# A change to a kernel

A Trainium2 kernel in raw Bass. Each change is traced through the code before it is run; then its result is given, and at the end why.

## The inputs

From the reference program:

~~~python
kernel_name = 'mk_adaln_ffn_d4_seqx_r8_4fa4eb'
~~~

The reference program's inputs, by name, type and shape:

~~~text
x: float32 [64, 32, 512]
cond_128: float32 [64, 128]
fside_S_0: float32 [32]
L0_cond_weight: float32 [32, 8, 9]
L0_cond_c_weight: float32 [32, 128]
L0_ffn_W_org: float32 [512, 512]
L0_ffn_lora_down: float32 [8, 512, 64]
L0_ffn_lora_up: float32 [8, 64, 512]
L0_ffn_lora_keys: float32 [8, 128]
L0_ffn_Wq: float32 [128, 512]
L1_cond_W0: float32 [128, 128]
L1_cond_b0: float32 [128]
L1_cond_W1: float32 [128, 128]
L1_cond_b1: float32 [128]
L1_cond_W2: float32 [128, 8]
L1_cond_b2: float32 [8]
L1_cond_weight: float32 [8, 32, 32, 1]
L1_cond_bias_k: float32 [8, 32]
L1_ffn_A_w: float32 [512, 512]
L1_ffn_B_w: float32 [512, 512]
L1_ffn_Wq_w: float32 [16, 512]
L1_ffn_keys: float32 [64, 16]
L2_cond_weight: float32 [32, 8, 9]
L2_cond_c_weight: float32 [32, 128]
L2_ffn_W: float32 [512, 512]
L2_ffn_b: float32 [512]
L2_ffn_A: float32 [512, 32]
L2_ffn_Bmat: float32 [32, 512]
L2_ffn_LiMEs: float32 [8, 32]
L3_cond_W0: float32 [128, 128]
L3_cond_b0: float32 [128]
L3_cond_W1: float32 [128, 128]
L3_cond_b1: float32 [128]
L3_cond_W2: float32 [128, 8]
L3_cond_b2: float32 [8]
L3_cond_weight: float32 [8, 32, 32, 1]
L3_cond_bias_k: float32 [8, 32]
L3_ffn_W: float32 [512, 512]
L3_ffn_bias: float32 [512]
L3_ffn_A: float32 [16, 16, 512]
L3_ffn_Bf: float32 [16, 512, 16]
L3_ffn_coeffs: float32 [16]
L3_ffn_scales: float32 [16]
~~~

## The kernel

This version passes the check below. Parts that the changes do not touch are left out, as marked.

~~~python
from contextlib import ExitStack
import concourse.bass as bass
from concourse import mybir
ALU = mybir.AluOpType
ACT = mybir.ActivationFunctionType
AX = mybir.AxisListType
F32 = mybir.dt.float32
F32R = mybir.dt.float32r
P = 128
B, S, D = 64, 32, 512
R, M = 4, 128
TB = P // S
NT = B // TB
G = 4
NG = NT // G
GB = G * TB
E0 = 8
K1 = 8
E1, RANK1 = 64, 8
Z2, E2 = 32, 8
ZS = 3 * Z2
SLICES = ZS + 2 * E2
EPS = 1e-6
WARM_UP = 8
TAKEN = -3.0e38
def columns(*sizes):
    starts = [0]
    for n in sizes:
        starts.append(starts[-1] + n)
    return starts
# ... lines 31 to 34 left out
def build(nc, t_in, out, scratch, scratch_agg, scratch_bias):
    ctx = ExitStack()
    with ctx:
        def sb(name, shape, dt=F32):
            return ctx.enter_context(nc.sbuf_tensor(name, shape, dt))
        def sem(name):
            return ctx.enter_context(nc.semaphore(name))
        WA_at = -(-nc.sbuf_base // 32) * 32
        WA = [[sb(f"wa{j}_{h}", [P, 4, D], F32R) for h in ("hi", "lo")] for j in range(3)]
        WB_at = -(-nc.sbuf_base // 32) * 32
        WB = [[sb(f"wb{j}_{h}", [P, 4, D], F32R) for h in ("hi", "lo")] for j in range(2)]
        worg, lora_dn, lora_up = WA
        w2, w3 = WA[0], WA[1]
        a1, b1 = WB
        ST_at = -(-nc.sbuf_base // 32) * 32
        ST = [sb(f"st_{h}", [P, G, D], F32R) for h in ("hi", "lo")]
        def over(name, shape, at, room_at, room, dt=F32):
            size = 4
            for n in shape[1:]:
                size *= n
            assert at + size <= room
            return nc.alloc_sbuf_tensor_at(name, shape, dt, offset=room_at + at)
        def over_wb(name, shape, at):
            return over(name, shape, at, WB_at, 4 * 4 * D * 4)
        def over_st(name, shape, at):
            return over(name, shape, at, ST_at, 2 * G * D * 4)
        def over_up(name, shape, at, dt=F32):
            return over(name, shape, WA_ROOM + at, WA_at, 3 * WA_ROOM // 2, dt)
        KB = 1024
        WA_ROOM = 2 * 2 * 4 * D * 4
# ... lines 65 to 78 left out
        bmat = over_st("bmat", [ZS + 2, D], 12 * KB)
# ... lines 80 to 90 left out
        F = sb("F", [P, G, D])
        Y = [sb(f"y_{h}", [P, R, G * P], F32R) for h in ("hi", "lo")]
        xf_at = -(-nc.sbuf_base // 32) * 32
        xf = sb("xf", [P, G, TB, M])
        ZP = over("zp_r", [ZS + 2, G * P], 0, xf_at, G * D * 4, F32R)
        BM = over("bmat_r", [ZS + 2, D], 2 * KB, xf_at, G * D * 4, F32R)
        XH = [sb(f"xhat_{h}", [P, 2, TB, M + 2], F32R) for h in ("hi", "lo")]
        conv_w = [[sb(f"conv{j}_{h}", [P, 3, P], F32R) for h in ("hi", "lo")] for j in range(2)]
        MX = sb("mix", [P, G, P])
# ... lines 100 to 110 left out
        SLW = [sb(f"slice_{h}", [P, R, SLICES], F32R) for h in ("hi", "lo")]
# ... lines 112 to 135 left out
        pb = [ctx.enter_context(nc.psum_tensor(f"bank{i}", [P, D], F32)) for i in range(8)]
        NAMES = """cst_in setup_in setup2_in kernels_in conv0_in conv2_in org_in dn_in up_in x_in stage_in w2s_in
            agg_stored agg_in out_done spill_done b3_in
            ones_set border_set kq1_zero conv_w_hi conv_w_lo ctx_ps ctx_ready
            tables_ps kq0_sb kq1_hi kq1_lo alt_sb slice_w_hi slice_w_lo bias3_added gelu_table
            hid_ps hid_sb att_ps att_max att_exp att_inv att_ready attT_ps attT_sb
            bias_ps bias_sb bias_stored bias_in agg_ps agg_sb org_lo raw_hi raw_lo
            xh_hi xh_lo y_ps y_f yt_ps y_hi y_lo ysum_done
            sc0_ps sc0_max sc0_exp sc0_inv coef_p coef_ps coef_sb h_ps h_f h_hi h_lo ff_ps x_new rows_sb
            stage_hi stage_lo mx_ready
            sct_ps sct_sb sc1_ps sc1_sb top_a took_a top_b took_b top_neg gate_exp gate_sum gate_ready
            z_ps zg_f zt_ps zt_hi zt_lo
            sl_ps sl_sb z2_sb anc_ps anc_sb anc_max anc_all anc_eps anc_inv
            lg_step lg_exp lg_sig w_ready wT_ps wT_sb pm_ps zp_ready zp_hi zp_lo ones2_set bm_hi bm_m bm_ready delta_ps delta_new
            e3_ready b3_ready w3_ps w3_f w3_hi w3_lo""".split()
        s = {n: sem(n) for n in NAMES}
        xf_in = [sem(f"xf_in{t}") for t in range(G)]
        block = ctx.enter_context(nc.Block())
        def upto(layer, i, t):
            return G * i + (layer * NT + t + 1)
        def mix_bank(i):
            return 4 + i if i else 0
        def alone(eng):
            eng.wait_ge(s["cst_in"], 16)
        def x_tile(i, t):
            return x[:, bass.ds(i * G + t, 1), :].rearrange("p a n -> p (a n)")
        def conv_view(v):
            return v.rearrange("p (b r o) -> p r b o", b=TB, r=R)
        def y_view(v, t):
            return v[:, :, t * P:(t + 1) * P].rearrange("p r (b o) -> p r b o", b=TB)
        @block.sync
        def _(sp):
# ... lines 168 to 187 left out
            def next_xhat(i):
                for t in range(G):
                    sp.wait_ge(s["xh_lo"], upto(0, i, t))
                    sp.dma_start(xf[:, t], xh_dram[bass.ds(i * G + (G + t), 1)].rearrange("a p b m -> (a p) b m")).then_inc(xf_in[t], 16)
            def stage1_in(i, first=False):
                if first:
                    sp.wait_ge(s["conv_w_lo"], 2)
                else:
                    sp.wait_ge(s["stage_lo"], 2 * i)
                for j, w in enumerate((a1_dram, b1_dram)):
                    sp.dma_start(stage[:, j], w[:, bass.ds(i, 1), :].rearrange("p a n -> p (a n)")).then_inc(s["stage_in"], 16)
# ... lines 199 to 255 left out
        def _(act):
# ... lines 257 to 261 left out
            def conv_w_hi(j):
                copy(conv_w[j][0][:, :, :].rearrange("p a n -> p (a n)"), stage[:, j, 0:3 * P], ACT.Copy).then_inc(s["conv_w_hi"], 1)
            def xhat_hi(layer, i, t):
                act.wait_ge(xf_in[t], 16 * i + 16 * (layer // 2 * NG + 1))
                copy(XH[0][:, t % 2, :, 1:M + 1], xf[:, t], ACT.Copy).then_inc(s["xh_hi"], 1)
            def conv_y_hi(layer, i, t):
                act.wait_ge(s["yt_ps"], upto(layer // 2, i, t))
                copy(y_view(Y[0], t), conv_view(pb[4 + t][:, :]), ACT.Copy).then_inc(s["y_hi"], 1)
            def gelu(k):
                for j in range(2):
                    act.wait_ge(s["hid_ps"], 2 * k + 2)
                    copy(hid[:, j, k, :], pb[6][:, (2 * k + j) * B:(2 * k + j + 1) * B], ACT.Gelu,
                         bias=cst[:, C_MB + 2 * j + k:C_MB + 2 * j + k + 1]).then_inc(s["hid_sb"], 1)
            def raw_hi(j, raw, c):
                copy(WA[j][0][:, c], raw[:, c, :], ACT.Copy).then_inc(s["raw_hi"], 1)
            def exp0(i):
                act.wait_ge(s["sc0_max"], i + 1)
                copy(sc_e[:, :], pb[0][0:GB, 0:E0], ACT.Exp, bias=sc_nm[:, 0:1], accum_out=sc_s[:, 0:1]).then_inc(s["sc0_exp"], 1)
                act.wait_ge(s["coef_ps"], i + 1)
                copy(coef[:, :, :], pb[1][:, 0:4 * GB].rearrange("p (c b) -> p c b", c=4), ACT.Copy).then_inc(s["coef_sb"], 1)
            def h_hi(i):
                for c in range(4):
                    act.wait_ge(s["h_f"], 4 * i + (c + 1))
                    copy(ST[0][:, c], F[:, c], ACT.Copy).then_inc(s["h_hi"], 1)
            def stage_hi(dst, i, slot):
                copy(dst[:, bass.ds(i, 1), :].rearrange("p a n -> p (a n)"), stage[:, slot], ACT.Copy).then_inc(s["stage_hi"], 1)
            def stage1_hi(i):
                act.wait_ge(s["stage_in"], 32 * i + 32)
                stage_hi(a1[0], i, 0)
                stage_hi(b1[0], i, 1)
# ... lines 292 to 342 left out
            def conv_layer(layer, i):
                for t in range(2):
                    xhat_hi(layer, i, t)
                for t in range(2, G):
                    act.wait_ge(s["y_ps"], upto(layer, i, t - 2))
                    xhat_hi(layer, i, t)
                for t in range(G):
                    conv_y_hi(layer, i, t)
# ... lines 351 to 355 left out
            def row_copy(layer, i, t):
                act.wait_ge(s["y_ps"], upto(layer, i, t) - G)
                if layer == 1:
                    act.wait_ge(s["xh_lo"], NT)
                    act.wait_ge(s["x_new"], upto(0, i, t))
                else:
                    act.wait_ge(s["delta_new"], G * i + (t + 1))
                rows = xf[:, t].rearrange("p b m -> p (b m)") if layer == 1 else rows3[:, t]
                copy(rows, x_tile(i, t), ACT.Copy).then_inc(s["rows_sb"], 1)
            def mix_y_hi(layer, i, t):
                act.wait_ge(s["y_f"], upto(layer, i, t))
                copy(Y[0][:, :, t * P:(t + 1) * P], F[:, t].rearrange("p (r n) -> p r n", r=R), ACT.Copy).then_inc(s["y_hi"], 1)
# ... lines 368 to 384 left out
            with act.Fori(0, NG) as i:
                conv_layer(2, i)
                act.wait_ge(s["sl_ps"], i + 1)
                copy(sl_ring[ZS:SLICES, :].rearrange("p (j two) -> p j two", two=2),
                     pb[0][ZS:SLICES, :].rearrange("p (j two) -> p j two", two=2)[:, :, 1:2].broadcast_to((2 * E2, G * P // 2, 2)),
                     ACT.Identity, bias=cst[ZS:SLICES, C_SB:C_SB + 1]).then_inc(s["sl_sb"], 1)
            act.wait_ge(s["b3_in"], 80)
            act.wait_ge(s["y_ps"], 3 * NT)
            copy(BM[:, :], bmat[:, :], ACT.Copy).then_inc(s["bm_hi"], 1)
            act.wait_ge(s["lg_step"], 4)
            copy(lg[:, 3], lg[:, 2], ACT.Exp).then_inc(s["lg_exp"], 1)
            act.wait_ge(s["lg_step"], 8)
            copy(lg[:, 6], lg[:, 5], ACT.Exp, scale=-2.0).then_inc(s["lg_sig"], 1)
            def mix_w_sb(i):
                act.wait_ge(s["wT_ps"], i + 1)
                copy(w2T[:, i], pb[mix_bank(i)][0:E2, :], ACT.Copy).then_inc(s["wT_sb"], 1)
            def zp_hi(i):
                act.wait_ge(s["zp_ready"], i + 1)
                copy(ZP[0:ZS, :], zp[:, i], ACT.Copy).then_inc(s["zp_hi"], 1)
            def w3_hi(c):
                act.wait_ge(s["w3_f"], c + 1)
                copy(w3[0][:, c], w3_raw[:, c], ACT.Copy).then_inc(s["w3_hi"], 1)
            mix_w_sb(0)
            w3_hi(0)
            w3_hi(1)
            zp_hi(0)
            mix_w_sb(1)
            w3_hi(2)
            row_copy(3, 0, 0)
            row_copy(3, 0, 1)
            w3_hi(3)
            mix_w_sb(2)
            mix_w_sb(3)
            row_copy(3, 0, 2)
            row_copy(3, 0, 3)
            for t in range(G):
                mix_y_hi(3, 0, t)
            with act.Fori(1, NG) as i:
                act.wait_ge(s["delta_ps"], G * i)
                act.wait_ge(s["zp_ready"], NG)
                copy(ZP[0:ZS, :], zp[:, bass.ds(i, 1), :].rearrange("p a n -> p (a n)"), ACT.Copy).then_inc(s["zp_hi"], 1)
                for t in range(G):
                    row_copy(3, i, t)
# ... lines 428 to 430 left out
        def _(pool):
            def lo(dst, v, hi):
                return nc.gpsimd.tensor_tensor(dst, v, hi.bitcast(F32), ALU.subtract)
            def conv_w_lo(j):
                pool.wait_ge(s["conv_w_hi"], j + 1)
                lo(conv_w[j][1][:, :, :].rearrange("p a n -> p (a n)"), stage[:, j, 0:3 * P],
                   conv_w[j][0][:, :, :].rearrange("p a n -> p (a n)")).then_inc(s["conv_w_lo"], 1)
            def xhat_lo(layer, i, t):
                pool.wait_ge(s["xh_hi"], upto(layer // 2, i, t))
                lo(XH[1][:, t % 2, :, 1:M + 1], xf[:, t], XH[0][:, t % 2, :, 1:M + 1]).then_inc(s["xh_lo"], 1)
            def raw_lo(j, raw, c):
                pool.wait_ge(s["raw_hi"], 4 * j + c + 1)
                lo(WA[j][1][:, c], raw[:, c, :], WA[j][0][:, c]).then_inc(s["raw_lo"], 1)
            def h_lo(i):
                for c in range(4):
                    pool.wait_ge(s["h_hi"], 4 * i + (c + 1))
                    lo(ST[1][:, c], F[:, c], ST[0][:, c]).then_inc(s["h_lo"], 1)
            def stage_lo(w, i, slot, n):
                pool.wait_ge(s["stage_hi"], n)
                lo(w[1][:, bass.ds(i, 1), :].rearrange("p a n -> p (a n)"), stage[:, slot],
                   w[0][:, bass.ds(i, 1), :].rearrange("p a n -> p (a n)")).then_inc(s["stage_lo"], 1)
            pool.wait_ge(s["xh_lo"], 2)
            for t in range(2, G):
                xhat_lo(0, 0, t)
# ... lines 455 to 468 left out
            def mixing(layer, i):
                pool.wait_ge(s["y_ps"], upto(layer, i, G - 1) - G)
                nc.gpsimd.tensor_tensor(
                    MX[:, :, :].rearrange("p t (b o) -> p t b o", b=TB),
                    agg[:, bass.ds(i * G, G), :].unsqueeze(2).broadcast_to((P, G, TB, S)),
                    cst[:, C_BLK:C_BLK + TB].unsqueeze(1).unsqueeze(3).broadcast_to((P, G, TB, S)), ALU.mult).then_inc(s["mx_ready"], 1)
            pool.wait_ge(s["agg_in"], 16)
            with pool.Fori(0, NG) as i:
                mixing(1, i)
                stage_lo(w2, i, 0, i + (2 * NG + 1))
            with pool.Fori(0, NG) as i:
                for t in range(G):
                    xhat_lo(2, i, t)
            pool.wait_ge(s["anc_max"], 2)
            nc.gpsimd.partition_all_reduce(amax_all[:, :], amax[:, :], P, bass.bass_isa.ReduceOp.max).then_inc(s["anc_all"], 1)
            def add_bias(i):
                for t in range(G):
                    pool.wait_ge(s["rows_sb"], upto(1, i, t))
                    nc.gpsimd.tensor_tensor(x_tile(i, t), x_tile(i, t), bias3[:, :], ALU.add).then_inc(s["bias3_added"], 1)
            pool.wait_ge(s["agg_in"], 32)
            mixing(3, 0)
            for c in range(4):
                pool.wait_ge(s["w3_hi"], c + 1)
                lo(w3[1][:, c], w3_raw[:, c], w3[0][:, c]).then_inc(s["w3_lo"], 1)
            pool.wait_ge(s["b3_in"], 80)
            add_bias(0)
            with pool.Fori(1, NG) as i:
# ... lines 496 to 498 left out
        def _(dve):
            tt, stt, ts = nc.vector.tensor_tensor, nc.vector.scalar_tensor_tensor, nc.vector.tensor_scalar
            nc.vector.memset(ones[:, :], 1.0).then_inc(s["ones_set"], 1)
            for w in KQ1:
                nc.vector.memset(w[:, :, :].bitcast(F32), 0.0).then_inc(s["kq1_zero"], 1)
            for h in range(2):
                nc.vector.memset(XH[h][:, :, :, 0:M + 2:M + 1].bitcast(F32), 0.0).then_inc(s["border_set"], 1)
            def conv_y(layer, i, t):
                dve.wait_ge(s["y_ps"], upto(layer, i, t))
                tt(F[:, t].rearrange("p (b m) -> p b m", b=TB), pb[t][:, :].rearrange("p (b m) -> p b m", b=TB),
                   ctx_b[:, layer // 2, bass.ds(i * GB + t * TB, TB)].unsqueeze(2).broadcast_to((P, TB, M)),
                   ALU.add).then_inc(s["y_f"], 1)
            def conv_y_lo(layer, i, t):
                dve.wait_ge(s["y_hi"], upto(layer, i, t))
                tt(y_view(Y[1], t), conv_view(pb[4 + t][:, :]), y_view(Y[0], t).bitcast(F32), ALU.subtract).then_inc(s["y_lo"], 1)
            def sum_rows(t):
                nc.vector.reduce_sum(ysum[:, :, t * TB:(t + 1) * TB], conv_view(pb[4 + t][:, :]), AX.X).then_inc(s["ysum_done"], 1)
            def add_to_x(layer, i, t, scale=None):
                dve.wait_ge(s["ff_ps"], upto(layer, i, t))
                if layer == 3:
                    dve.wait_ge(s["bias3_added"], G * i + (t + 1))
                xt = x_tile(i, t)
                if scale:
                    stt(xt, pb[4 + t][:, :], scale, xt, ALU.mult, ALU.add).then_inc(s["x_new"], 1)
                else:
                    tt(xt, pb[4 + t][:, :], xt, ALU.add).then_inc(s["x_new"], 1)
            def softmax0(i):
                dve.wait_ge(s["sc0_ps"], i + 1)
                nc.vector.reduce_max(sc_nm[:, :], pb[0][0:GB, 0:E0], AX.X, negate=True).then_inc(s["sc0_max"], 1)
                dve.wait_ge(s["sc0_exp"], i + 1)
                nc.vector.reciprocal(sc_r[:, :], sc_s[:, :]).then_inc(s["sc0_inv"], 1)
                dve.wait_ge(s["sc0_inv"], i + 1)
                ts(sc_p[:, :, :], sc_e[:, :].unsqueeze(2).broadcast_to((GB, E0, 64)), sc_r[:, 0:1], None, ALU.mult).then_inc(s["coef_p"], 1)
            def experts0(i):
                dve.wait_ge(s["coef_sb"], i + 1)
                for c in range(4):
                    dve.wait_ge(s["h_ps"], 4 * i + (c + 1))
                    tt(F[:, c].rearrange("p (b o) -> p b o", b=GB), pb[(c + 2) % 4][:, :].rearrange("p (b o) -> p b o", b=GB),
                       coef[:, c, :].unsqueeze(2).broadcast_to((P, GB, S)), ALU.mult).then_inc(s["h_f"], 1)
                dve.wait_ge(s["x_in"], 16 * NG)
                for t in range(G):
                    add_to_x(0, i, t)
            dve.wait_ge(s["conv_w_hi"], 1)
            tt(conv_w[0][1][:, :, :].rearrange("p a n -> p (a n)"), stage[:, 0, 0:3 * P],
               conv_w[0][0][:, :, :].rearrange("p a n -> p (a n)").bitcast(F32), ALU.subtract).then_inc(s["conv_w_lo"], 1)
            for t in range(2):
                dve.wait_ge(s["xh_hi"], t + 1)
# ... lines 546 to 594 left out
            def mix_y(layer, i, t):
                dve.wait_ge(s["y_ps"], upto(layer, i, t))
                tt(F[:, t].rearrange("p (r n) -> p r n", r=R), pb[t][:, :].rearrange("p (r n) -> p r n", r=R),
                   y_bias[:, bass.ds((i * G + t) * P, P)].unsqueeze(1).broadcast_to((P, R, P)), ALU.add).then_inc(s["y_f"], 1)
            def mix_y_lo(layer, i, t):
                dve.wait_ge(s["y_hi"], upto(layer, i, t))
                tt(Y[1][:, :, t * P:(t + 1) * P], F[:, t].rearrange("p (r n) -> p r n", r=R),
                   Y[0][:, :, t * P:(t + 1) * P].bitcast(F32), ALU.subtract).then_inc(s["y_lo"], 1)
            dve.wait_ge(s["bias_in"], 16)
            with dve.Fori(0, NG) as i:
                group_no = dve.snap(i + 1)
                tile_no = [dve.snap(G * i + (t + 1)) for t in range(G)]
                def zt_lo(t):
                    dve.wait_ge(s["zt_hi"], tile_no[t])
                    tt(ST[1][:, t], pb[t][:, :], ST[0][:, t].bitcast(F32), ALU.subtract).then_inc(s["zt_lo"], 1)
                mix_y(1, i, 0)
                for t in range(1, G):
# ... lines 612 to 614 left out
                dve.wait_ge(s["sc1_ps"], group_no)
                nc.vector.tensor_copy(sc1[:, :, :], pb[1][:, :].rearrange("p (t e) -> p t e", t=G)[:, :, 0:E1]).then_inc(s["sc1_sb"], 1)
                alone(dve)
                dve.wait_ge(s["sc1_sb"], group_no)
                for t in range(G):
                    nc.vector.max(top[:, t, 0], sc1[:, t]).then_inc(s["top_a"], 1)
                dve.wait_ge(s["top_a"], tile_no[G - 1])
                ts(g_nm[:, :].unsqueeze(2), top[:, :, 0, 0:1], -1.0, None, ALU.mult).then_inc(s["top_neg"], 1)
                for t in range(G):
                    nc.vector.match_replace(g1[:, t], top[:, t, 0], sc1[:, t], TAKEN).then_inc(s["took_a"], 1)
                alone(dve)
                dve.wait_ge(s["took_a"], tile_no[G - 1])
                for t in range(G):
                    nc.vector.max(top[:, t, 1], g1[:, t]).then_inc(s["top_b"], 1)
                alone(dve)
                dve.wait_ge(s["top_b"], tile_no[G - 1])
                for t in range(G):
                    nc.vector.match_replace(g2[:, t], top[:, t, 1], g1[:, t], TAKEN).then_inc(s["took_b"], 1)
                dve.wait_ge(s["took_b"], tile_no[G - 1])
                for t in range(G):
# ... lines 635 to 637 left out
                dve.wait_ge(s["gate_sum"], tile_no[G - 1])
                nc.vector.reciprocal(g_r[:, :], g_s[:, :]).then_inc(s["gate_ready"], 1)
                dve.wait_ge(s["gate_ready"], group_no)
                for t in range(G):
                    if t == G - 1:
                        zt_lo(0)
                    dve.wait_ge(s["z_ps"], tile_no[t])
                    stt(F[:, t].rearrange("p (e r) -> p e r", e=E1), pb[4 + t][:, :].rearrange("p (e r) -> p e r", e=E1),
                        g_r[:, t:t + 1], gate[:, t].unsqueeze(2).broadcast_to((P, E1, RANK1)), ALU.mult, ALU.mult)\
                        .then_inc(s["zg_f"], 1)
                for t in range(1, G):
                    zt_lo(t)
                for t in range(G):
                    add_to_x(1, i, t, scale=2.0)
            def split_bmat():
                dve.wait_ge(s["bm_hi"], 1)
                tt(BM[2 * Z2:ZS, :], bmat[2 * Z2:ZS, :], BM[2 * Z2:ZS, :].bitcast(F32), ALU.subtract).then_inc(s["bm_ready"], 1)
                ts(bmat_t[ZS:ZS + 2, :], BM[ZS:ZS + 2, :].bitcast(F32), cst[ZS:ZS + 2, C_LO:C_LO + 1], None, ALU.mult).then_inc(s["bm_m"], 1)
                nc.vector.memset(ZP[ZS:ZS + 2, :].bitcast(F32), 1.0).then_inc(s["ones2_set"], 1)
                dve.wait_ge(s["bm_m"], 1)
                stt(BM[ZS:ZS + 2, :], bmat[ZS:ZS + 2, :], cst[ZS:ZS + 2, C_LO + 1:C_LO + 2], bmat_t[ZS:ZS + 2, :], ALU.mult, ALU.add)\
                    .then_inc(s["bm_ready"], 1)
            def conv2_y(i, last=False):
                conv_y(2, i, 0)
                conv_y(2, i, 1)
                conv_y(2, i, 2)
                conv_y_lo(2, i, 0)
                conv_y(2, i, 3)
                for t in range(1, G):
                    conv_y_lo(2, i, t)
                add_to_x(2, i, 0)
                dve.wait_ge(s["sl_ps"], i + 1)
                ts(z2[:, bass.ds(i * (G * P), G * P)], pb[0][0:ZS, :], 1.0, None, ALU.mult).then_inc(s["z2_sb"], 1)
                if last:
                    split_bmat()
                add_to_x(2, i, 1)
                dve.wait_ge(s["anc_ps"], i + 1)
                nc.vector.tensor_copy(anc[:, bass.ds(i * G, G), :], pb[1][:, 0:G * 2 * E2].rearrange("p (t e) -> p t e", t=G))\
                    .then_inc(s["anc_sb"], 1)
            with dve.Fori(0, NG - 1) as i:
                conv2_y(i)
                add_to_x(2, i, 2)
                add_to_x(2, i, 3)
            dve.wait_ge(s["b3_in"], 80)
            dve.wait_ge(s["e3_ready"], 1)
            for c in range(2):
                ts(b3_scaled[:, c], b3_raw[:, c], e3w[:, c:c + 1], None, ALU.mult).then_inc(s["b3_ready"], 1)
            conv2_y(NG - 1, last=True)
            dve.wait_ge(s["anc_sb"], NG)
            for h in range(2):
                nc.vector.tensor_reduce(amax[:, h:h + 1], anc[:, :, h * E2:(h + 1) * E2], AX.XY, ALU.max,
                                        apply_absolute_value=True).then_inc(s["anc_max"], 1)
            add_to_x(2, NG - 1, 2)
            dve.wait_ge(s["anc_all"], 1)
            ts(ascale[:, :], amax_all[:, :], EPS, 2.0, ALU.max, ALU.mult).then_inc(s["anc_eps"], 1)
            dve.wait_ge(s["anc_eps"], 1)
            nc.vector.reciprocal(arecip[:, :], ascale[:, :]).then_inc(s["anc_inv"], 1)
            dve.wait_ge(s["anc_inv"], 1)
            step = [0]
            def then(ins):
                step[0] += 1
                ins.then_inc(s["lg_step"], 1)
                dve.wait_ge(s["lg_step"], step[0])
            def per_tile(v):
                return v.unsqueeze(2).broadcast_to((P, NT, E2))
            then(ts(lg[:, 0], anc[:, :, 0:E2], arecip[:, 0:1], None, ALU.mult))
            then(stt(lg[:, 1], anc[:, :, E2:2 * E2], arecip[:, 1:2], lg[:, 0], ALU.mult, ALU.add))
            then(nc.vector.reduce_max(lgs[:, 0], lg[:, 1], AX.X))
            then(tt(lg[:, 2], lg[:, 1], per_tile(lgs[:, 0]), ALU.subtract))
            dve.wait_ge(s["lg_exp"], 1)
            then(nc.vector.reduce_sum(lgs[:, 1], lg[:, 3], AX.X))
            then(nc.vector.reciprocal(lgs[:, 2], lgs[:, 1]))
            then(tt(lg[:, 4], lg[:, 3], per_tile(lgs[:, 2]), ALU.mult))
            for n in range(NT):
                last = nc.vector.max(ltop[:, n], lg[:, 4, n])
            last.then_inc(s["w_ready"], 1)
            dve.wait_ge(s["w_ready"], 1)
            then(tt(lg[:, 5], lg[:, 4], ltop[:, :, 1:2].broadcast_to((P, NT, E2)), ALU.subtract))
            add_to_x(2, NG - 1, 3)
            dve.wait_ge(s["lg_sig"], 1)
            then(ts(lg[:, 5], lg[:, 6], 1.0, None, ALU.add))
            then(nc.vector.reciprocal(lg[:, 6], lg[:, 5]))
# ... lines 720 to 722 left out
            then(nc.vector.reciprocal(lgs[:, 3], lgs[:, 2]))
            tt(lg[:, 0], lg[:, 7], per_tile(lgs[:, 3]), ALU.mult).then_inc(s["w_ready"], 1)
            def scale_z(i):
                dve.wait_ge(s["pm_ps"], i + 1)
                stt(zp[:, i], pb[mix_bank(i)][0:ZS, :], 0.5, z2[:, i * G * P:(i + 1) * G * P], ALU.mult, ALU.mult).then_inc(s["zp_ready"], 1)
            def zp_lo(i):
                dve.wait_ge(s["zp_hi"], i + 1)
                zp_i = zp[Z2:2 * Z2, bass.ds(i, 1), :].rearrange("p a n -> p (a n)")
                tt(ZP[Z2:2 * Z2, :], zp_i, ZP[Z2:2 * Z2, :].bitcast(F32), ALU.subtract).then_inc(s["zp_lo"], 1)
            def add_delta(i, t):
                dve.wait_ge(s["delta_ps"], G * i + (t + 1))
                xt = x_tile(i, t)
                tt(xt, pb[t][:, :], xt, ALU.add).then_inc(s["delta_new"], 1)
            def w3_sum(c):
                dve.wait_ge(s["w3_ps"], c + 1)
                tt(w3_raw[:, c], pb[4 + c][:, :], w3_raw[:, c], ALU.add).then_inc(s["w3_f"], 1)
            w3_sum(0)
            w3_sum(1)
            scale_z(0)
            zp_lo(0)
            w3_sum(2)
            add_delta(0, 0)
            w3_sum(3)
            for t in range(1, G):
                add_delta(0, t)
            dve.wait_ge(s["bias_in"], 32)
            mix_y(3, 0, 0)
            mix_y(3, 0, 1)
            mix_y_lo(3, 0, 0)
            scale_z(1)
            mix_y(3, 0, 2)
            mix_y_lo(3, 0, 1)
            scale_z(2)
# ... lines 756 to 778 left out
        def _(pe):
            mm = nc.tensor.matmul
            def mm3(out, lh, ll, rh, rl, first, last):
                mm(out, lh, rh, start=first, stop=False, skip_group_check=True)
                mm(out, lh, rl, start=False, stop=False, skip_group_check=True)
                return mm(out, ll, rh, start=False, stop=last, skip_group_check=True)
            def conv(layer, i, t):
                pe.wait_ge(s["xh_hi"], upto(layer // 2, i, t))
                pe.wait_ge(s["xh_lo"], upto(layer // 2, i, t))
                wh, wl = conv_w[layer // 2]
                for d in range(3):
                    last = mm3(pb[t][:, :].rearrange("p (b m) -> p b m", b=TB), wh[:, d, :], wl[:, d, :],
                               XH[0][:, t % 2, :, d:d + M], XH[1][:, t % 2, :, d:d + M], d == 0, d == 2)
                last.then_inc(s["y_ps"], 1)
            def turn(layer, i, t):
                pe.wait_ge(s["y_f"], upto(layer, i, t))
                for n in range(4):
                    last = nc.tensor.transpose(pb[4 + t][:, n * P:(n + 1) * P], F[:, t, n * P:(n + 1) * P], ident)
                last.then_inc(s["yt_ps"], 1)
            def bank_read(layer, i, t):
                pe.wait_ge(s["x_new"], upto(layer, i, t) - G)
            def from_y(layer, i, t, w, last_group=True, phases=range(R)):
                pe.wait_ge(s["y_hi"], upto(layer, i, t))
                pe.wait_ge(s["y_lo"], upto(layer, i, t))
                if layer == 0:
                    pe.wait_ge(s["ysum_done"], upto(layer, i, t))
                for r in phases:
                    last = mm3(pb[4 + t][:, :], Y[0][:, r, t * P:(t + 1) * P], Y[1][:, r, t * P:(t + 1) * P],
                               w[0][:, r, :], w[1][:, r, :], r == 0, last_group and r == R - 1)
                return last
            def scores0(i):
                pe.wait_ge(s["ysum_done"], upto(0, i, G - 1))
                for r in range(R):
                    last = mm(pb[0][0:GB, 0:E0], ysum[:, r, :], kq0[:, r, :], start=(r == 0), stop=(r == R - 1), skip_group_check=True)
                last.then_inc(s["sc0_ps"], 1)
            def coefficients0(i):
                pe.wait_ge(s["coef_p"], i + 1)
                for c in range(4):
                    last = mm(pb[1][:, c * GB:(c + 1) * GB], sc_p[:, 2 * c:2 * c + 2].rearrange("p e k -> p (e k)"),
                              cst[0:GB, 0:GB], start=(c == 0), stop=True, skip_group_check=True)
                last.then_inc(s["coef_ps"], 1)
            def h0(i):
                for c in range(4):
                    if c == 3:
                        pe.wait_ge(s["coef_sb"], i + 1)
                    for r in range(R):
                        last = mm3(pb[(c + 2) % 4][:, :], lora_dn[0][:, r, c * P:(c + 1) * P], lora_dn[1][:, r, c * P:(c + 1) * P],
                                   Y[0][:, r, :], Y[1][:, r, :], r == 0, r == R - 1)
                    last.then_inc(s["h_ps"], 1)
            def up0(i):
                for c in range(4):
                    pe.wait_ge(s["h_hi"], 4 * i + (c + 1))
                    pe.wait_ge(s["h_lo"], 4 * i + (c + 1))
                    for t in range(G):
                        last = mm3(pb[4 + t][:, :], ST[0][:, c, t * P:(t + 1) * P], ST[1][:, c, t * P:(t + 1) * P],
                                   lora_up[0][:, c, :], lora_up[1][:, c, :], False, c == 3)
                        if c == 3:
                            last.then_inc(s["ff_ps"], 1)
# ... lines 837 to 845 left out
            def hidden(k):
                for j in range(2):
                    w = S_MW + (2 * j + k) * P
                    mm(pb[6][:, (2 * k + j) * B:(2 * k + j + 1) * B], setup[:, w:w + P], condT if k == 0 else hid[:, j, 0, :],
                       start=(j == 0), stop=True, skip_group_check=True).then_inc(s["hid_ps"], 1)
            hidden(0)
            def tables(part):
                for r in range(R):
                    if part == 0:
                        last = mm(pb[5][:, r * E0:(r + 1) * E0], setup[:, S_WQ0 + r * M:S_WQ0 + (r + 1) * M], cst[:, C_KEYS0:C_KEYS0 + E0],
                                  start=(r == 0), stop=True, skip_group_check=True)
                    elif part == 1:
                        last = mm(pb[5][:, 32 + r * E2:32 + (r + 1) * E2], setup32[:, T_A2T + r * M:T_A2T + (r + 1) * M],
                                  setup32[:, T_LIMEST:T_LIMEST + E2], start=False, stop=True, skip_group_check=True)
                    else:
                        last = mm(pb[5][:, 64 + r * E1:64 + (r + 1) * E1], setup32[0:16, T_WQ1 + r * M:T_WQ1 + (r + 1) * M],
                                  setup32[0:16, T_KEYS1:T_KEYS1 + E1], start=False, stop=True, skip_group_check=True)
                last.then_inc(s["tables_ps"], 1)
# ... lines 864 to 901 left out
            def mix_kernels(j):
                for h in range(2):
                    mm(pb[2 * j + h][0:B, :], attT[:, j, :], kernels[:, j, h * D:(h + 1) * D], start=True, stop=True)\
                        .then_inc(s["agg_ps"], 1)
# ... lines 906 to 939 left out
            def mix(layer, i, t):
                pe.wait_ge(s["mx_ready"], i + (layer // 2 * NG + 1))
                pe.wait_ge(s["rows_sb"], upto(layer // 2, i, t))
                for r in range(R):
                    rows = xf[:, t, r, :] if layer == 1 else rows3[:, t, r * M:(r + 1) * M]
                    last = mm(pb[t][:, r * P:(r + 1) * P], rows, MX[:, t], start=True, stop=True)
                last.then_inc(s["y_ps"], 1)
            def turn_z(i, t):
                pe.wait_ge(s["zg_f"], G * i + (t + 1))
                for c in range(4):
                    last = nc.tensor.transpose(pb[t][:, c * P:(c + 1) * P], F[:, t, c * P:(c + 1) * P], ident)
                last.then_inc(s["zt_ps"], 1)
            pe.wait_ge(s["stage_lo"], 2 * NG)
            with pe.Fori(0, NG) as i:
                for t in range(G):
                    mix(1, i, t)
                bank_read(1, i, 0)
                from_y(1, i, 0, a1).then_inc(s["z_ps"], 1)
                bank_read(1, i, G - 1)
                from_y(1, i, 1, a1, phases=range(1))
# ... lines 960 to 969 left out
                last.then_inc(s["sc1_ps"], 1)
                from_y(1, i, 1, a1, phases=range(2, R)).then_inc(s["z_ps"], 1)
                from_y(1, i, 2, a1).then_inc(s["z_ps"], 1)
                from_y(1, i, 3, a1, phases=range(R - 1))
                turn_z(i, 0)
                from_y(1, i, 3, a1, phases=range(R - 1, R)).then_inc(s["z_ps"], 1)
                turn_z(i, 1)
                turn_z(i, 2)
                for t in range(G):
# ... lines 979 to 982 left out
                    for c in range(4):
                        last = mm3(pb[4 + t][:, :], ST[0][:, t, c * P:(c + 1) * P], ST[1][:, t, c * P:(c + 1) * P],
                                   b1[0][:, c, :], b1[1][:, c, :], c == 0, c == 3)
                    last.then_inc(s["ff_ps"], 1)
            pe.wait_ge(s["stage_lo"], 3 * NG)
            pe.wait_ge(s["slice_w_lo"], 1)
            pe.wait_ge(s["conv_w_lo"], 2)
            with pe.Fori(0, NG) as i:
                conv(2, i, 0)
                pe.wait_ge(s["x_new"], upto(2, i, 2) - G)
                conv(2, i, 1)
                bank_read(2, i, 0)
# ... lines 995 to 999 left out
                bank_read(2, i, 2)
                turn(2, i, 2)
                from_y(2, i, 0, w2, phases=range(2))
                bank_read(2, i, 3)
                turn(2, i, 3)
                from_y(2, i, 0, w2, phases=range(2, R)).then_inc(s["ff_ps"], 1)
                from_y(2, i, 1, w2, phases=range(1))
                pe.wait_ge(s["y_hi"], upto(2, i, G - 1))
                pe.wait_ge(s["y_lo"], upto(2, i, G - 1))
                for r in range(R):
                    last = mm3(pb[0][0:SLICES, :], SLW[0][:, r, :], SLW[1][:, r, :], Y[0][:, r, :], Y[1][:, r, :], r == 0, r == R - 1)
                last.then_inc(s["sl_ps"], 1)
                from_y(2, i, 1, w2, phases=range(1, R)).then_inc(s["ff_ps"], 1)
                pe.wait_ge(s["sl_sb"], i + 1)
                pe.wait_ge(s["z2_sb"], i + 1)
                for t in range(G):
                    last = mm(pb[1][:, t * 2 * E2:(t + 1) * 2 * E2], sl_ring[ZS:SLICES, t * P:(t + 1) * P], cst[ZS:SLICES, ZS:SLICES],
                              start=(t == 0), stop=True, skip_group_check=True)
                last.then_inc(s["anc_ps"], 1)
                from_y(2, i, 2, w2).then_inc(s["ff_ps"], 1)
                from_y(2, i, 3, w2).then_inc(s["ff_ps"], 1)
            pe.wait_ge(s["b3_ready"], 2)
            def merge_w3(c, k):
                return mm(pb[4 + c][:, :], a3_raw[:, k, c * M:(c + 1) * M], b3_scaled[:, k, :], start=(k == 0), stop=(k == 1))
            for c in range(3):
                pe.wait_ge(s["x_new"], 3 * NT - G + c + 1)
                merge_w3(c, 0)
                merge_w3(c, 1).then_inc(s["w3_ps"], 1)
            pe.wait_ge(s["x_new"], 3 * NT)
            merge_w3(3, 0)
            pe.wait_ge(s["w_ready"], 2)
            def turn_w(i):
                for t in range(G):
                    last = nc.tensor.transpose(pb[mix_bank(i)][0:E2, t * P:(t + 1) * P], lg[:, 0, G * i + t], ident)
                last.then_inc(s["wT_ps"], 1)
            def mix_limes(i):
                pe.wait_ge(s["wT_sb"], i + 1)
                mm(pb[mix_bank(i)][0:ZS, :], cst[0:E2, C_LIMES:C_LIMES + ZS], w2T[:, i, :], start=True, stop=True).then_inc(s["pm_ps"], 1)
            def deltas(i):
                pe.wait_ge(s["zp_hi"], i + 1)
                pe.wait_ge(s["zp_lo"], i + 1)
                for t in range(G):
                    mm(pb[t][:, :], ZP[:, t * P:(t + 1) * P], BM[:, :], start=True, stop=True).then_inc(s["delta_ps"], 1)
            turn_w(0)
            merge_w3(3, 1).then_inc(s["w3_ps"], 1)
            mix_limes(0)
            pe.wait_ge(s["w3_f"], 2)
            turn_w(1)
            pe.wait_ge(s["bm_ready"], 2)
            pe.wait_ge(s["ones2_set"], 1)
            deltas(0)
            pe.wait_ge(s["w3_f"], 3)
            turn_w(2)
            mix_limes(1)
            def apply_w3(i, t):
                from_y(3, i, t, w3).then_inc(s["ff_ps"], 1)
            mix(3, 0, 0)
            pe.wait_ge(s["w3_f"], 4)
            turn_w(3)
            mix(3, 0, 1)
            mix_limes(2)
            mix_limes(3)
            mix(3, 0, 2)
            mix(3, 0, 3)
            pe.wait_ge(s["w3_lo"], 4)
            apply_w3(0, 0)
            with pe.Fori(1, NG) as i:
                pe.wait_ge(s["zp_ready"], 2)
                bank_read(3, i - 1, G - 1)
                apply_w3(i - 1, 1)
                pe.wait_ge(s["y_f"], upto(3, i - 1, G - 1))
                deltas(i)
                pe.wait_ge(s["zp_ready"], NG)
                apply_w3(i - 1, 2)
                mix(3, i, 0)
# ... lines 1075 to 1083 left out
def kernel(**inputs):
# ... lines 1085 to 1087 left out
    def a(name):
        return np.asarray(inputs[name])
    def dec(w):
        return w.reshape(*w.shape[:-1], M, R).swapaxes(-1, -2).reshape(w.shape)
    def chunks(w):
        return w.reshape(w.shape[0] // P, P, -1).swapaxes(0, 1)
    def banded(w):
        per = w.shape[1]
        out = np.zeros((S, R, 3, R, S), np.float32)
        for d in range(3):
            for rp in range(R):
                for r in range(R):
                    k = R * (d - 1) + rp - r + 4
                    if 0 <= k < w.shape[2]:
                        for g in range(S // per):
                            out[g * per:(g + 1) * per, rp, d, r, g * per:(g + 1) * per] = w[g * per:(g + 1) * per, :, k].T
        return out.reshape(P, 3 * P)
    def pack(rows, width, *parts):
        out = np.zeros((rows, width), np.float32)
        for at, v in parts:
            v = v.reshape(v.shape[0], -1)
            out[:v.shape[0], at:at + v.shape[1]] = v
        return out
    w2t = a("L2_ffn_W").T
    w3t = a("L3_ffn_W").T
    def rows_dec(w):
        return w.reshape(M, R, -1)
    two = ("L1", "L3")
    row = np.arange(P)
    cst = pack(P, C_ALL,
               (C_IDENT, np.eye(P)),
               (C_BLK, row[:, None] // S == np.arange(TB)),
               (C_FSIDE, np.tile(a("fside_S_0"), R)[:, None]),
# ... lines 1121 to 1124 left out
               (C_LIMES, np.tile(a("L2_ffn_LiMEs"), (1, 3))),
# ... lines 1126 to 1129 left out
    slices[:, :, 0:ZS] = np.tile(rows_dec(a("L2_ffn_A")), (1, 1, 3))
    slices[:, :, ZS + E2:] = rows_dec(w2t[:, 0:E2])
    setup = pack(P, S_ALL,
                 (S_COND, a("cond_128").T),
                 (S_CTX, np.concatenate([np.tile(a(f"{n}_cond_c_weight").T, (1, R)) for n in ("L0", "L2")], 1)),
# ... lines 1135 to 1165 left out
    t_in = {n: nc.dram_tensor(f"in_{n}", v.shape, mybir.dt.from_np(v.dtype), kind="ExternalInput").ap()
            for n, v in arrays.items()}
    out = nc.dram_tensor("out_x", (B, S, R, M), F32, kind="ExternalOutput").ap()
    scratch = nc.dram_tensor("scratch_x", (B, S, R, M), F32).ap()
    scratch_agg = nc.dram_tensor("scratch_agg", (2, B, S * S), F32).ap()
    scratch_bias = nc.dram_tensor("scratch_bias", (2, B, S), F32).ap()
# ... lines 1172 to 1176 left out
~~~

## The check

Each version is built for the chip and then run in the instruction-level simulator with its race detector on. The run must end, and the outputs must be finite and agree with the reference within bounds. A version can fail by a data race, a semaphore race, a deadlock, NaN or inf, wrong values, a read of memory that it has not written, or a refusal by the build. The simulator fills memory that was never written with NaN and refuses most reads of bytes that still belong to an earlier tile.

## Change 1, to the kernel above

~~~diff
--- before.py
+++ after.py
@@ -146,7 +146,7 @@
             sct_ps sct_sb sc1_ps sc1_sb top_a took_a top_b took_b top_neg gate_exp gate_sum gate_ready
             z_ps zg_f zt_ps zt_hi zt_lo
             sl_ps sl_sb z2_sb anc_ps anc_sb anc_max anc_all anc_eps anc_inv
-            lg_step lg_exp lg_sig w_ready wT_ps wT_sb pm_ps zp_ready zp_hi zp_lo ones2_set bm_hi bm_m bm_ready delta_ps delta_new
+            lg_step lg_exp lg_sig w_ready wT_ps wT_sb pm_ps zp_ready zp_hi zp_lo ones2_set bm_hi bm_lo bm_m bm_ready delta_ps delta_new
             e3_ready b3_ready w3_ps w3_f w3_hi w3_lo""".split()
         s = {n: sem(n) for n in NAMES}
         xf_in = [sem(f"xf_in{t}") for t in range(G)]
@@ -406,9 +406,9 @@
                 copy(w3[0][:, c], w3_raw[:, c], ACT.Copy).then_inc(s["w3_hi"], 1)
             mix_w_sb(0)
             w3_hi(0)
+            mix_w_sb(1)
+            zp_hi(0)
             w3_hi(1)
-            zp_hi(0)
-            mix_w_sb(1)
             w3_hi(2)
             row_copy(3, 0, 0)
             row_copy(3, 0, 1)
@@ -479,7 +479,13 @@
             with pool.Fori(0, NG) as i:
                 for t in range(G):
                     xhat_lo(2, i, t)
+            pool.wait_ge(s["xh_lo"], 2 * NT)
+            nc.gpsimd.memset(ZP[ZS:ZS + 2, :].bitcast(F32), 1.0).then_inc(s["ones2_set"], 1)
+            pool.wait_ge(s["bm_hi"], 1)
+            pool.wait_ge(s["ones2_set"], 1)
+            lo(BM[2 * Z2:ZS, :], bmat[2 * Z2:ZS, :], BM[2 * Z2:ZS, :]).then_inc(s["bm_lo"], 1)
             pool.wait_ge(s["anc_max"], 2)
+            pool.wait_ge(s["bm_lo"], 1)
             nc.gpsimd.partition_all_reduce(amax_all[:, :], amax[:, :], P, bass.bass_isa.ReduceOp.max).then_inc(s["anc_all"], 1)
             def add_bias(i):
                 for t in range(G):
@@ -649,11 +655,8 @@
                     zt_lo(t)
                 for t in range(G):
                     add_to_x(1, i, t, scale=2.0)
-            def split_bmat():
-                dve.wait_ge(s["bm_hi"], 1)
-                tt(BM[2 * Z2:ZS, :], bmat[2 * Z2:ZS, :], BM[2 * Z2:ZS, :].bitcast(F32), ALU.subtract).then_inc(s["bm_ready"], 1)
+            def split_b():
                 ts(bmat_t[ZS:ZS + 2, :], BM[ZS:ZS + 2, :].bitcast(F32), cst[ZS:ZS + 2, C_LO:C_LO + 1], None, ALU.mult).then_inc(s["bm_m"], 1)
-                nc.vector.memset(ZP[ZS:ZS + 2, :].bitcast(F32), 1.0).then_inc(s["ones2_set"], 1)
                 dve.wait_ge(s["bm_m"], 1)
                 stt(BM[ZS:ZS + 2, :], bmat[ZS:ZS + 2, :], cst[ZS:ZS + 2, C_LO + 1:C_LO + 2], bmat_t[ZS:ZS + 2, :], ALU.mult, ALU.add)\
                     .then_inc(s["bm_ready"], 1)
@@ -668,9 +671,8 @@
                 add_to_x(2, i, 0)
                 dve.wait_ge(s["sl_ps"], i + 1)
                 ts(z2[:, bass.ds(i * (G * P), G * P)], pb[0][0:ZS, :], 1.0, None, ALU.mult).then_inc(s["z2_sb"], 1)
-                if last:
-                    split_bmat()
-                add_to_x(2, i, 1)
+                if not last:
+                    add_to_x(2, i, 1)
                 dve.wait_ge(s["anc_ps"], i + 1)
                 nc.vector.tensor_copy(anc[:, bass.ds(i * G, G), :], pb[1][:, 0:G * 2 * E2].rearrange("p (t e) -> p t e", t=G))\
                     .then_inc(s["anc_sb"], 1)
@@ -687,7 +689,7 @@
             for h in range(2):
                 nc.vector.tensor_reduce(amax[:, h:h + 1], anc[:, :, h * E2:(h + 1) * E2], AX.XY, ALU.max,
                                         apply_absolute_value=True).then_inc(s["anc_max"], 1)
-            add_to_x(2, NG - 1, 2)
+            add_to_x(2, NG - 1, 1)
             dve.wait_ge(s["anc_all"], 1)
             ts(ascale[:, :], amax_all[:, :], EPS, 2.0, ALU.max, ALU.mult).then_inc(s["anc_eps"], 1)
             dve.wait_ge(s["anc_eps"], 1)
@@ -704,6 +706,7 @@
             then(stt(lg[:, 1], anc[:, :, E2:2 * E2], arecip[:, 1:2], lg[:, 0], ALU.mult, ALU.add))
             then(nc.vector.reduce_max(lgs[:, 0], lg[:, 1], AX.X))
             then(tt(lg[:, 2], lg[:, 1], per_tile(lgs[:, 0]), ALU.subtract))
+            add_to_x(2, NG - 1, 2)
             dve.wait_ge(s["lg_exp"], 1)
             then(nc.vector.reduce_sum(lgs[:, 1], lg[:, 3], AX.X))
             then(nc.vector.reciprocal(lgs[:, 2], lgs[:, 1]))
@@ -738,9 +741,11 @@
                 tt(w3_raw[:, c], pb[4 + c][:, :], w3_raw[:, c], ALU.add).then_inc(s["w3_f"], 1)
             w3_sum(0)
             w3_sum(1)
+            dve.wait_ge(s["bm_hi"], 1)
+            split_b()
             scale_z(0)
+            w3_sum(2)
             zp_lo(0)
-            w3_sum(2)
             add_delta(0, 0)
             w3_sum(3)
             for t in range(1, G):
@@ -1009,13 +1014,14 @@
                 for r in range(R):
                     last = mm3(pb[0][0:SLICES, :], SLW[0][:, r, :], SLW[1][:, r, :], Y[0][:, r, :], Y[1][:, r, :], r == 0, r == R - 1)
                 last.then_inc(s["sl_ps"], 1)
-                from_y(2, i, 1, w2, phases=range(1, R)).then_inc(s["ff_ps"], 1)
+                from_y(2, i, 1, w2, phases=range(1, R - 1))
                 pe.wait_ge(s["sl_sb"], i + 1)
                 pe.wait_ge(s["z2_sb"], i + 1)
                 for t in range(G):
                     last = mm(pb[1][:, t * 2 * E2:(t + 1) * 2 * E2], sl_ring[ZS:SLICES, t * P:(t + 1) * P], cst[ZS:SLICES, ZS:SLICES],
                               start=(t == 0), stop=True, skip_group_check=True)
                 last.then_inc(s["anc_ps"], 1)
+                from_y(2, i, 1, w2, phases=range(R - 1, R)).then_inc(s["ff_ps"], 1)
                 from_y(2, i, 2, w2).then_inc(s["ff_ps"], 1)
                 from_y(2, i, 3, w2).then_inc(s["ff_ps"], 1)
             pe.wait_ge(s["b3_ready"], 2)
@@ -1025,8 +1031,6 @@
                 pe.wait_ge(s["x_new"], 3 * NT - G + c + 1)
                 merge_w3(c, 0)
                 merge_w3(c, 1).then_inc(s["w3_ps"], 1)
-            pe.wait_ge(s["x_new"], 3 * NT)
-            merge_w3(3, 0)
             pe.wait_ge(s["w_ready"], 2)
             def turn_w(i):
                 for t in range(G):
@@ -1041,16 +1045,19 @@
                 for t in range(G):
                     mm(pb[t][:, :], ZP[:, t * P:(t + 1) * P], BM[:, :], start=True, stop=True).then_inc(s["delta_ps"], 1)
             turn_w(0)
-            merge_w3(3, 1).then_inc(s["w3_ps"], 1)
+            pe.wait_ge(s["x_new"], 3 * NT)
+            merge_w3(3, 0)
             mix_limes(0)
             pe.wait_ge(s["w3_f"], 2)
             turn_w(1)
-            pe.wait_ge(s["bm_ready"], 2)
+            merge_w3(3, 1).then_inc(s["w3_ps"], 1)
+            mix_limes(1)
+            pe.wait_ge(s["bm_lo"], 1)
+            pe.wait_ge(s["bm_ready"], 1)
             pe.wait_ge(s["ones2_set"], 1)
             deltas(0)
             pe.wait_ge(s["w3_f"], 3)
             turn_w(2)
-            mix_limes(1)
             def apply_w3(i, t):
                 from_y(3, i, t, w3).then_inc(s["ff_ps"], 1)
             mix(3, 0, 0)
~~~

### Trace

**Step 1. The hunks.**
1. NAMES gains `bm_lo`.
2. ACT: order becomes `mix_w_sb(0)`, `w3_hi(0)`, `mix_w_sb(1)`, `zp_hi(0)`, `w3_hi(1)`, `w3_hi(2)`.
3. Pool: after the layer 2 loop, a memset of ZP rows 96–97 and the subtraction into BM rows 64–95 (`bm_lo`), before the all-reduce.
4. DVE: `split_bmat` becomes `split_b`, holding only BM rows 96–97; its `bm_hi` wait moves to the caller.
5. `conv2_y`: the last call has no split and no `add_to_x(..., 1)`.
6. `add_to_x` tile 1 moves after the amax reductions, tile 2 after lg step 4.
7. DVE: `split_b` goes before `scale_z(0)`, and `w3_sum(2)` before `zp_lo(0)`.
8. PE: the anchor matmuls (bank 1) go before the last phase of `from_y(2, i, 1)` (bank 5).
9. PE: both halves of `merge_w3(3, ·)` (bank 7) move later, `mix_limes(1)` moves earlier, and the waits become `bm_lo` 1, `bm_ready` 1 and `ones2_set` 1.

**Step 2. Does the Pool memset overwrite xf bytes still in use?** ZP is at byte 0 of xf and is 512*4 = 2048 bytes, which is `xf[:, 0]`; BM is `xf[:, 1]`. The readers in layer 2 are `xhat_hi` and `xhat_lo`. B=64 and TB=4 give NT=16 and NG=4, so 2*NT is 32. `xh_lo` rises once per tile over layers 0 and 2, which is 32. Each `xhat_lo` waits for `xh_hi`, so the ACT reads are covered too. The last tiles wait for `xf_in` at 16*3 + 16*5 = 128, which is eight loads of 16, so those loads have landed. `pool.wait_ge(s["xh_lo"], 2 * NT)` closes this. The sync engine's later code is partly left out.

**Step 3. Are BM's writers ordered?** ACT writes all of BM after `b3_in` 80 and `y_ps` 48, then raises `bm_hi`. Pool waits `bm_hi` 1 and rewrites rows 64–95 from bmat. DVE waits `bm_hi` 1 and rewrites rows 96–97. The row ranges are disjoint. PE waits for both `bm_lo` and `bm_ready` at 1 before `deltas(0)`. `bm_ready` now has one increment, from the stt, and the printed wait asks for 1. The ts into `bmat_t` is followed by `dve.wait_ge(s["bm_m"], 1)` before its reader. Ordered.

ZP is split likewise: ACT writes rows 0–95, DVE rewrites rows 32–63 after `zp_hi`, and Pool owns 96–97, which PE covers through `ones2_set`.

**Step 4. Are the Pool operands legal?** All are in SBUF, so the rule in the Trainium skill's PSUM page that GpSimd cannot touch PSUM is respected. Starts are partitions 96 and 64. `lo` bitcasts `hi` to F32 and writes an F32R tile, as its other uses write `XH` and `w3`. Its input and output overlap element for element, not shifted. The Pool instructions have explicit waits on `ones2_set` and `bm_lo` between them. The memset bitcast has the form of the removed DVE memset. Legal.

**Step 5. Can Pool hold the chain up for ever?** Pool needs `bm_hi`, which ACT issues after its layer 2 loop and before its wait on `lg_step` 4. ACT needs `y_ps` 48, which comes from convolutions that PE finishes before the final anchors. The `b3_in` load's conditions are left out, but ACT already waited for it at this place. So `bm_lo`, then `anc_all`, can arrive without any later lg step. No cycle.

**Step 6. The x_new order.** In trips i=0..2 DVE adds tiles 0, 1, 2, 3. In the last group it adds 0 in `conv2_y`, 1 after amax, 2 after step 4, 3 after step 8. The counts stay 45, 46, 47, 48 in tile order. `merge_w3(c, ·)` waits 44+c+1, so banks 4, 5 and 6 are overwritten only after tiles 0, 1 and 2 are read. The removed wait for 48 reappears directly before `merge_w3(3, 0)`, guarding bank 7.

Could PE stall before giving DVE its `ff_ps`? PE issues all four `ff_ps` of the group before `b3_ready` and the merges, so DVE reaches `w_ready` 2 without needing PE.

**Step 7. The anchors before the last phase.** PE finishes phases 1–2 of tile 1 and waits for `sl_sb` and `z2_sb` at i+1. DVE raises `z2_sb` before `add_to_x(2, i, 1)`, and ACT needs only `sl_ps`. For i=0: `sl_ps` 1, `z2_sb` 1, anchors, `anc_ps` 1, phase 3, `ff_ps`. DVE then adds tile 1 and copies bank 1. In the last trip it copies bank 1 first, and `anc_ps` 4 does not depend on that tile.

Does the anchor group's `start=(t == 0)` hurt the open accumulation in bank 5? The Trainium skill's PSUM page confines the clearing to the output's own bank, and this one is bank 1. The next write to bank 1 is `conv(2, i+1, 1)`, after `x_new` for tile 2 of trip i, which follows the DVE anchor copy. In the last group it is `deltas(0)`, behind `zp_lo`. Bank 1's earlier convolution was read before the `y_hi` and `y_lo` that PE awaited.

**Step 8. The tail as a queue simulation.**
- PE: merges 0–2 (`w3_ps` 3), `w_ready` 2, `turn_w(0)` in bank 0, `merge_w3(3, 0)`, `mix_limes(0)` needs `wT_sb` 1.
- ACT: `mix_w_sb(0)` gives it. DVE: `w3_sum(0)`, `w3_sum(1)`, `split_b`, `scale_z(0)` on `pm_ps` 1.
- PE: `w3_f` 2, `turn_w(1)` in bank 5, whose w3 sum has been read; `merge_w3(3, 1)` gives `w3_ps` 4; `mix_limes(1)` needs `wT_sb` 2.
- ACT: `w3_hi(0)` on `w3_f` 1, `mix_w_sb(1)` gives `wT_sb` 2, then `zp_hi(0)` on `zp_ready` 1.
- DVE: `w3_sum(2)` needs `w3_ps` 3, present; `zp_lo(0)` on `zp_hi` 1.
- PE: `deltas(0)` starts. DVE: `add_delta(0, 0)`, `w3_sum(3)`. ACT: `w3_hi(1)`, `w3_hi(2)`, `row_copy` on `delta_new`.

The old ACT order would have put `mix_w_sb(1)` behind `zp_hi(0)`; both orders can progress, and this one meets the earlier `mix_limes(1)`. No wait points backward.

**Step 9. Bank hazards in the tail.** `deltas(0)` overwrites bank 0 after `scale_z(0)`, through `zp_hi`. `mix_limes(1)` overwrites bank 5 after ACT's copy, through `wT_sb` 2. Bank 7's two halves have only other banks' work between them, so its partial sum survives. `turn_w(2)` in bank 6 still waits for `w3_f` 3, and `turn_w(3)` for 4.

**Step 10. The longer lives of bmat and bmat_t.** `split_b` now reads bmat rows 96–97 after the lg steps. bmat lies in the dead ST area. The places of `bmat_t`, `lg`, `w2T`, `zp` and `rows3` are in left-out lines, so an overlap cannot be excluded. Of the late writers, `rows3` follows `delta_new`, which needs `bm_ready`. `w2T` fills a copy of eight partitions from `pb[...][0:E2, :]`, and the lines that declare it are not printed. This stays as the residual risk.

**Step 11. Values.** BM rows 64–95 still hold bmat minus its rounded part, rows 96–97 the same mixture, ZP rows 96–97 ones. The arithmetic is unchanged.

**Step 12. Weighing.** No printed line yields a fault. The riskiest new access is the Pool memset into xf's bytes, closed by `pool.wait_ge(s["xh_lo"], 2 * NT)`; next is the late bmat read, open only through unseen placements. The forecast is that the version should pass.

Verdict before the run: it passes the check (chance of passing: 83 in 100).

### Result

The version passed the check.

## Why change 1 passed

A near version failed with a data race:

~~~text
RaceCondition: Serialization hazard (Pool instruction with Q7 core 6 writing SBUF partitions 96-111 then Pool instruction with Q7 core 0 writing SBUF partitions 96-111): the earlier instruction is Pool instruction #76 and engine Pool is only synchronized with Pool instructions through #74 when the current instruction issues; two Q7 cores both reading, or both writing, the same 16 SBUF partitions at the same time can corrupt data and hang the Pool engine (seen on trn2 hardware). Make the Pool engine wait for the earlier instruction's completion before it issues the current one.
Earlier instruction:
[cut]
~~~

From that version to this one:

~~~diff
--- before.py
+++ after.py
@@ -480,8 +480,11 @@
                 for t in range(G):
                     xhat_lo(2, i, t)
+            pool.wait_ge(s["xh_lo"], 2 * NT)
             nc.gpsimd.memset(ZP[ZS:ZS + 2, :].bitcast(F32), 1.0).then_inc(s["ones2_set"], 1)
             pool.wait_ge(s["bm_hi"], 1)
+            pool.wait_ge(s["ones2_set"], 1)
             lo(BM[2 * Z2:ZS, :], bmat[2 * Z2:ZS, :], BM[2 * Z2:ZS, :]).then_inc(s["bm_lo"], 1)
             pool.wait_ge(s["anc_max"], 2)
+            pool.wait_ge(s["bm_lo"], 1)
             nc.gpsimd.partition_all_reduce(amax_all[:, :], amax[:, :], P, bass.bass_isa.ReduceOp.max).then_inc(s["anc_all"], 1)
             def add_bias(i):
~~~

The easiest break was on Pool, where new instructions start at partitions 96 and 64 between full-width ones. With the Q7 cores counted from the operand's start partition, the memset on `ZP[ZS:ZS + 2, :]` starts at 96, so core 0 serves partitions 96–111. `xhat_lo` starts at 0, so core 6 serves them. The GPSIMD page says consecutive Pool instructions are no barrier between cores; the exact rule, two cores both reading or both writing the same 16 partitions, comes from the message.

The near version put the memset right behind the `xhat_lo` loop, and the message reports core 6 writing, then core 0 writing, partitions 96–111. The instructions' text is cut; the pair is likely the last `xhat_lo` and the memset. `pool.wait_ge(s["xh_lo"], 2 * NT)` orders them: the count is 32, the increments of every tile of layers 0 and 2.

`pool.wait_ge(s["ones2_set"], 1)` and `pool.wait_ge(s["bm_lo"], 1)` do the same before the full-width `partition_all_reduce`, whose cores 4, 5 and 6 serve partitions that core 0 or 1 served in the added instructions. A version lacking only one of these waits was not run.

On a chip. No chip run of this version is shown, and a pass in the simulator leaves that open.

The trace in hindsight. The forecast was right. Step 2 reached the deciding line, `pool.wait_ge(s["xh_lo"], 2 * NT)`, with the right count of 32, but tested it only for reuse of xf's bytes. Step 4 listed the waits on `ones2_set` and `bm_lo`, yet nowhere was it asked which Q7 core serves partitions 96–111 in each instruction. Step 10 rested on unprinted placements, and step 5 touched the left-out `b3_in` load; the pass settles both for the simulator only.

To carry over. When Pool instructions with a start partition other than 0 are put among full-width ones, map cores to partitions for each from its own start, and check that a wait on the earlier instruction's semaphore separates any pair where different cores serve the same 16 partitions.
